# A change to a kernel

A Trainium2 kernel in Tile for eight cores. Each change is traced through the code before it is run; then its result is given, and at the end why.

## The inputs

From the reference program:

~~~python
kernel_name = 'mk_decoder_preln_d1_seqx_r2_d578eb'
~~~

The reference program's inputs, by name, type and shape, before any split over the cores:

~~~text
x: bfloat16 [8, 512, 512]
ctx_1024: bfloat16 [8, 512, 512]
L0_attn_W_attn: bfloat16 [512, 1536]
L0_attn_b_attn: bfloat16 [1536]
L0_attn_W_proj: bfloat16 [512, 512]
L0_attn_b_proj: bfloat16 [512]
L0_attn_q_gamma: bfloat16 [32]
L0_attn_q_beta: bfloat16 [32]
L0_attn_k_gamma: bfloat16 [32]
L0_attn_k_beta: bfloat16 [32]
L0_xattn_Wq: bfloat16 [512, 512]
L0_xattn_bq: bfloat16 [512]
L0_xattn_Wk: bfloat16 [512, 512]
L0_xattn_bk: bfloat16 [512]
L0_xattn_Wv: bfloat16 [512, 512]
L0_xattn_bv: bfloat16 [512]
L0_xattn_Wo: bfloat16 [512, 512]
L0_xattn_bo: bfloat16 [512]
L0_ffn_w_gate: bfloat16 [2048, 512]
L0_ffn_w_up: bfloat16 [2048, 512]
L0_ffn_w_down: bfloat16 [512, 2048]
~~~

## The kernel

This version passes the check below.

~~~python
import contextlib
import concourse.bass as bass
import concourse.tile as tile
from concourse import mybir
DT = mybir.dt
F32, BF16, FP16 = DT.float32, DT.bfloat16, DT.float16
ALU = mybir.AluOpType
AF = mybir.ActivationFunctionType
AX = mybir.AxisListType
MESH = ("core_a", "core_b", "hbm")
P, T, D, H, HD, INNER = 128, 512, 512, 16, 32, 2048
NT = T // P
NC = D // P
UH = 4
NU = NT * H // UH
UT = H // UH
NCH = 8
EPS = 1e-5
NEG = -1e30
CAUSAL = -1e9
SCALE = HD ** -0.5
GROUPS = [list(range(8))]
def input_shard_spec():
    return {
        "x": (MESH, None, None),
        "ctx_1024": (MESH, None, None),
        "L0_ffn_w_gate": (MESH, None),
        "L0_ffn_w_up": (MESH, None),
        "L0_ffn_w_down": (None, MESH),
    }
def kernel(tc, ins, outs):
    nc = tc.nc
    out = outs[0]
    V, S, G, PE = nc.vector, nc.scalar, nc.gpsimd, nc.tensor
    with contextlib.ExitStack() as es:
        cp = es.enter_context(tc.sbuf_pool(name="const", bufs=1))
        wp = es.enter_context(tc.sbuf_pool(name="work", bufs=2))
        sp = es.enter_context(tc.sbuf_pool(name="small", bufs=4))
        ps_a = es.enter_context(tc.psum_pool(name="ps_a", bufs=2))
        ps_b = es.enter_context(tc.psum_pool(name="ps_b", bufs=2))
        ps_d = es.enter_context(tc.psum_pool(name="ps_d", bufs=2))
        ps_o = es.enter_context(tc.psum_pool(name="ps_o", bufs=1))
        ps_m = es.enter_context(tc.psum_pool(name="ps_m", bufs=1))
        pro_stack = contextlib.ExitStack()
        pro = pro_stack.enter_context(tc.sbuf_pool(name="pro", bufs=1))
        wide = [False]
        turn = [0]
        def pm(shape, dtype=F32):
            if not wide[0]:
                return ps_m.tile(shape, dtype, name="m")
            turn[0] += 1
            pool, nm = ((ps_a, "a"), (ps_b, "b"), (ps_a, "a"), (ps_b, "b"), (ps_m, "m"))[turn[0] % 5]
            return pool.tile(shape, dtype, name=nm)
        x_sb = cp.tile([P, NT, D], BF16, name="x_sb")
        xr = ins["x"][0].rearrange("(t p) d -> p t d", p=P)
        nc.sync.dma_start(out=x_sb[:, 0:2], in_=xr[:, 0:2])
        wattn = pro.tile([P, NC, 3 * D], BF16, name="wattn")
        war = ins["L0_attn_W_attn"][:, :].rearrange("(c p) o -> p c o", p=P)
        for c in range(NC):
            nc.scalar.dma_start(out=wattn[:, c], in_=war[:, c])
        nc.sync.dma_start(out=x_sb[:, 2:4], in_=xr[:, 2:4])
        rvec = {}
        for n, w in (("L0_attn_b_attn", 3 * D), ("L0_attn_q_gamma", HD), ("L0_attn_q_beta", HD), ("L0_attn_k_gamma", HD),
                     ("L0_attn_k_beta", HD), ("L0_xattn_bk", D), ("L0_xattn_bv", D), ("L0_xattn_bq", D),
                     ("L0_attn_b_proj", D), ("L0_xattn_bo", D)):
            rvec[n] = cp.tile([1, w], BF16, name="row" + n)
        small = list(rvec)
        def load_rows(names):
            for n in names:
                nc.sync.dma_start(out=rvec[n][:], in_=ins[n][:].unsqueeze(0))
        load_rows(small[0:5])
        ctxT = pro.tile([P, NC, T], BF16, name="ctxT")
        nc.sync.dma_start_transpose(out=ctxT[:], in_=ins["ctx_1024"][0])
        wT = {}
        for n in ("Wk", "Wv", "Wq", "Wo"):
            wT[n] = (pro if n in ("Wk", "Wv") else cp).tile([P, NC, D], BF16, name="wT" + n)
        for n in ("Wk", "Wv"):
            nc.sync.dma_start_transpose(out=wT[n][:], in_=ins["L0_xattn_" + n][:, :])
        load_rows(small[5:])
        wproj = cp.tile([P, NC, D], BF16, name="wproj")
        nc.sync.dma_start(out=wproj[:], in_=ins["L0_attn_W_proj"][:, :].rearrange("(c p) o -> p c o", p=P))
        nc.sync.dma_start_transpose(out=wT["Wq"][:], in_=ins["L0_xattn_Wq"][:, :])
        wl = pro.tile([P, 3, 1024], BF16, name="wl")
        nc.sync.dma_start_transpose(out=wl[:, 0].rearrange("p (c o) -> p c o", c=NC), in_=ins["L0_ffn_w_gate"][:, :])
        nc.sync.dma_start_transpose(out=wl[:, 1].rearrange("p (c o) -> p c o", c=NC), in_=ins["L0_ffn_w_up"][:, :])
        nc.sync.dma_start_transpose(out=wl[:, 2].rearrange("p (c o) -> p c o", c=2), in_=ins["L0_ffn_w_down"][:, :])
        nc.sync.dma_start_transpose(out=wT["Wo"][:], in_=ins["L0_xattn_Wo"][:, :])
        def const(shape, dtype, name, value):
            t = cp.tile(shape, dtype, name=name)
            V.memset(t[:], value)
            return t
        neghalf = const([P, 1], F32, "neghalf", -0.5)
        eps_col = const([P, 1], F32, "eps_col", EPS)
        magic = const([P, 1], F32, "magic", -1536.0)
        ident = const([P, P], BF16, "ident", 0.0)
        G.affine_select(out=ident[:], in_=ident[:], compare_op=ALU.not_equal, fill=1.0, base=0, pattern=[[-1, P]], channel_multiplier=1)
        cmask = const([P, P], BF16, "cmask", 0.0)
        G.affine_select(out=cmask[:], in_=cmask[:], compare_op=ALU.is_ge, fill=CAUSAL, base=0, pattern=[[-1, P]], channel_multiplier=1)
        hmask = const([P, 4], F32, "hmask", 1.0)
        G.affine_select(out=hmask[:], in_=hmask[:], compare_op=ALU.is_ge, fill=0.0, base=0, pattern=[[-HD, 4]], channel_multiplier=1)
        G.affine_select(out=hmask[:], in_=hmask[:], compare_op=ALU.is_ge, fill=0.0, base=HD - 1, pattern=[[HD, 4]], channel_multiplier=-1)
        ones_row = const([1, P], BF16, "ones_row", 1.0)
        ones_bf = const([P, P], BF16, "ones_bf", 1.0)
        ones_f = const([P, P], F32, "ones_f", 1.0)
        blk = const([P, P], BF16, "blk", 1.0 / HD)
        V.tensor_tensor(blk[:].rearrange("p (a b) -> p a b", a=4), blk[:].rearrange("p (a b) -> p a b", a=4),
                        hmask[:].unsqueeze(2).to_broadcast([P, 4, HD]), ALU.mult)
        cen = cp.tile([P, P], BF16, name="cen")
        V.tensor_tensor(cen[:], ident[:], blk[:], ALU.subtract)
        ident16 = cp.tile([P, P], FP16, name="ident16")
        V.tensor_copy(ident16[:], ident[:])
        tgt = cp.tile([P, UH, 8], F32, name="tgt")
        for j in range(8):
            V.memset(tgt[:, :, j:j + 1], float(2 * (31 - j) - T - 1))
        def ln_stats(src):
            st = sp.tile([P, 6], F32, name="st")
            V.bn_stats(st[:], src)
            mv = sp.tile([P, 2], F32, name="mv")
            V.bn_aggr(mv[:], st[:])
            rs = sp.tile([P, 2], F32, name="rs")
            V.tensor_scalar(rs[:, 0:1], mv[:, 1:2], EPS, None, ALU.add)
            G.tensor_tensor(rs[:, 0:1], rs[:, 0:1], neghalf[:], ALU.pow)
            V.tensor_scalar(rs[:, 1:2], mv[:, 0:1], rs[:, 0:1], -1.0, ALU.mult, ALU.mult)
            return rs
        def transpose_tile(dst, src, n):
            for a in range(0, n, 4):
                pt = pm([P, 4, P], BF16)
                for c in range(4):
                    PE.transpose(pt[:, c], src[:, (a + c) * P:(a + c + 1) * P], ident[:])
                S.copy(dst[:, a:a + 4], pt[:])
        def transpose_q(dst, src, n):
            for a in range(0, n, 4):
                pt = pm([P, 4, P], FP16)
                for c in range(4):
                    PE.transpose(pt[:, c], src[:, (a + c) * P:(a + c + 1) * P], ident16[:])
                S.activation(dst[:, a:a + 4], pt[:], AF.Identity, bias=magic[:])
        wide[0] = True
        hT = pro.tile([P, NC, T], BF16, name="hT")
        for t in range(NT):
            rs = ln_stats(x_sb[:, t])
            h = wp.tile([P, D], BF16, name="h")
            S.activation(h[:], x_sb[:, t], AF.Identity, bias=rs[:, 1:2], scale=rs[:, 0:1])
            transpose_tile(hT[:, :, t * P:(t + 1) * P], h[:], NC)
        pc0 = ps_d.tile([P, 20], F32, name="d")
        def column(j, row):
            PE.matmul(pc0[:, j:j + 1], row, ones_row[0:1, 0:1], start=True, stop=True)
        for j in range(8):
            column(j, rvec["L0_attn_b_attn"][:, j * P:(j + 1) * P])
        for j, n in enumerate(("q_gamma", "q_beta", "k_gamma", "k_beta")):
            rep = cp.tile([1, 4, HD], BF16, name="rep" + n)
            V.tensor_copy(rep[:], rvec["L0_attn_" + n][:].unsqueeze(1).to_broadcast([1, 4, HD]))
            column(8 + j, rep[:].rearrange("p a b -> p (a b)"))
        for j in range(4):
            column(12 + j, rvec["L0_xattn_bk"][:, j * P:(j + 1) * P])
            column(16 + j, rvec["L0_xattn_bq"][:, j * P:(j + 1) * P])
        colf = cp.tile([P, 20], F32, name="colf")
        V.tensor_copy(colf[:], pc0[:])
        V.tensor_scalar(colf[:, 8:10], colf[:, 8:10], SCALE, None, ALU.mult)
        V.tensor_scalar(colf[:, 16:20], colf[:, 16:20], SCALE, None, ALU.mult)
        qT = cp.tile([P, 4, T], BF16, name="qT")
        kpad = cp.tile([P, H, T], BF16, name="kpad")
        for b in (0, 4, 1, 5, 2, 6, 3, 7):
            pq = pm([P, T])
            for c in range(NC):
                PE.matmul(pq[:], wattn[:, c, b * P:(b + 1) * P], hT[:, c], start=c == 0, stop=c == NC - 1)
            raw = pro.tile([P, T], BF16, name="qraw", bufs=2)
            V.tensor_scalar(raw[:], pq[:], colf[:, b:b + 1], None, ALU.add)
            pc = ps_d.tile([P, T], F32, name="d")
            PE.matmul(pc[:], cen[:], raw[:], start=True, stop=True)
            sq = pro.tile([P, T], BF16, name="sq", bufs=2)
            S.activation(sq[:], pc[:], AF.Square)
            pv = pm([P, T])
            PE.matmul(pv[:], blk[:], sq[:], start=True, stop=True)
            rstd = pro.tile([P, T], F32, name="rstd", bufs=2)
            S.activation(rstd[:], pv[:], AF.Abs_reciprocal_sqrt, bias=eps_col[:])
            j = 8 if b < 4 else 10
            qn = pro.tile([P, T], BF16, name="qn", bufs=2)
            V.scalar_tensor_tensor(qn[:], pc[:], colf[:, j:j + 1], rstd[:], ALU.mult, ALU.mult)
            if b < 4:
                V.tensor_scalar(qT[:, b], qn[:], colf[:, j + 1:j + 2], None, ALU.add)
            else:
                for r in range(4):
                    G.tensor_scalar(kpad[:, (b - 4) * 4 + r], qn[:], colf[:, j + 1:j + 2], hmask[:, r:r + 1], ALU.add, ALU.mult)
        vaug = cp.tile([P, NT, H, HD + 1], BF16, name="vaug")
        G.memset(vaug[:, :, :, HD:HD + 1], 1.0)
        for t in range(NT):
            pv = pm([P, D])
            for c in range(NC):
                PE.matmul(pv[:], hT[:, c, t * P:(t + 1) * P], wattn[:, c, 2 * D:], start=c == 0, stop=False)
            PE.matmul(pv[:], ones_row[:], rvec["L0_attn_b_attn"][:, 2 * D:], start=False, stop=True)
            S.copy(vaug[:, t, :, 0:HD], pv[:].rearrange("p (h d) -> p h d", h=H))
        xkpad = cp.tile([P, H, T], BF16, name="xkpad")
        xvaug = cp.tile([P, NT, H, HD + 1], BF16, name="xvaug")
        def context_kv():
            for b in range(4):
                pk = pm([P, T])
                for c in range(NC):
                    PE.matmul(pk[:], wT["Wk"][:, c, b * P:(b + 1) * P], ctxT[:, c], start=c == 0, stop=c == NC - 1)
                kt = pro.tile([P, T], BF16, name="qn", bufs=2)
                S.activation(kt[:], pk[:], AF.Identity, bias=colf[:, 12 + b:13 + b])
                for r in range(4):
                    V.tensor_scalar(xkpad[:, b * 4 + r], kt[:], hmask[:, r:r + 1], None, ALU.mult)
            G.memset(xvaug[:, :, :, HD:HD + 1], 1.0)
            for t in range(NT):
                pv = pm([P, D])
                for c in range(NC):
                    PE.matmul(pv[:], ctxT[:, c, t * P:(t + 1) * P], wT["Wv"][:, c], start=c == 0, stop=False)
                PE.matmul(pv[:], ones_row[:], rvec["L0_xattn_bv"][:], start=False, stop=True)
                S.copy(xvaug[:, t, :, 0:HD], pv[:].rearrange("p (h d) -> p h d", h=H))
        wscale = cp.tile([P, 9], F32, name="wscale")
        wall = cp.tile([P, 8, 3, 1024], BF16, name="wall")
        def ffn_weights():
            parts = cp.tile([P, 4], F32, name="wparts")
            V.memset(parts[:], 0.0)
            for wi in range(3):
                junk = pro.tile([P, 1024], BF16, name="junk")
                S.activation(junk[:], wl[:, wi], AF.Abs, accum_out=parts[:, wi:wi + 1])
            allp = cp.tile([P, 8, 4], F32, name="allp")
            with tc.collective(replica_groups=GROUPS, shared_outs=[allp[:]], sems=1) as cc:
                cc.remote_dma_broadcast_einops(allp[:], parts[:], remote_sem=cc.sems[0], repeat="R p f -> S p R f")
                cc.wait_inc(cc.sems[0], 16, acquire=[allp[:]])
            tot = cp.tile([P, 4], F32, name="wtot")
            V.tensor_reduce(tot[:], allp[:].rearrange("p r f -> p f r"), AX.X, ALU.add)
            pt = pm([P, 4])
            PE.matmul(pt[:, 0:3], ones_f[:], tot[:, 0:3], start=True, stop=True)
            V.tensor_scalar(wscale[:, 0:3], pt[:, 0:3], 1.0 / (D * INNER), 1e-5, ALU.mult, ALU.max)
            V.tensor_scalar(wscale[:, 3:6], wscale[:, 0:3], 0.5, None, ALU.mult)
            V.tensor_scalar(wscale[:, 6:9], wscale[:, 0:3], -0.5, None, ALU.mult)
            for wi in range(3):
                neg = pro.tile([P, 1024], BF16, name="junk")
                V.tensor_scalar(neg[:], wl[:, wi], wscale[:, 6 + wi:7 + wi], None, ALU.is_lt)
                V.scalar_tensor_tensor(wl[:, wi], wl[:, wi], wscale[:, 3 + wi:4 + wi], neg[:], ALU.is_gt, ALU.subtract)
            with tc.collective(replica_groups=GROUPS, shared_outs=[wall[:]], sems=1) as cc:
                cc.remote_dma_broadcast_einops(wall[:].rearrange("p r a b -> p r (a b)"), wl[:].rearrange("p a b -> p (a b)"),
                                               remote_sem=cc.sems[0], repeat="R p f -> S p R f")
                cc.wait_inc(cc.sems[0], 16, acquire=[wall[:]])
        x1s, xqs, x2s, osb, selfo = {}, {}, {}, {}, {}
        outr = out.rearrange("r (t p) d -> t p r d", p=P)
        obank = ps_o.tile([P, 3, UH, HD + 1], F32, name="obank")
        def normalize(o, o_ps):
            rec = sp.tile([P, UH, 1], F32, name="rec")
            V.reciprocal(rec[:], o_ps[:, :, HD:HD + 1])
            V.tensor_tensor(o, o_ps[:, :, 0:HD], rec[:].to_broadcast([P, UH, HD]), ALU.mult)
        def project(o, w, brow):
            oT = wp.tile([P, NC, P], BF16, name="oT")
            transpose_tile(oT[:], o[:].rearrange("p h d -> p (h d)"), NC)
            pp = pm([P, D])
            for c in range(NC):
                PE.matmul(pp[:], oT[:, c], w[:, c], start=c == 0, stop=False)
            PE.matmul(pp[:], ones_row[:], brow[:], start=False, stop=True)
            return pp
        def self_head(i, h):
            nk = i + 1
            if h == 0:
                selfo[i] = wp.tile([P, H, HD], BF16, name="o"), sp.tile([P, H], F32, name="mx")
            o, mx = selfo[i]
            if h % UH == 0:
                selfo["ps"] = obank[:, 0]
            s = ps_a.tile([P, T], F32, name="a")
            PE.matmul(s[:, 0:nk * P], qT[:, h // 4, i * P:nk * P], kpad[:, h, 0:nk * P], start=True, stop=False)
            PE.matmul(s[:, i * P:nk * P], ident[:], cmask[:], start=False, stop=True)
            V.tensor_reduce(mx[:, h:h + 1], s[:, 0:nk * P], AX.X, ALU.max)
            dg = wp.tile([P, P], BF16, name="dg", bufs=4)
            G.tensor_scalar(dg[:], ident[:], mx[:, h:h + 1], -1.0, ALU.mult, ALU.mult)
            st = ps_d.tile([P, 4, P], F32, name="d")
            for j in range(nk):
                PE.matmul(st[:, j], kpad[:, h, j * P:(j + 1) * P], qT[:, h // 4, i * P:nk * P], start=True, stop=False)
                PE.matmul(st[:, j], ones_bf[:], dg[:], start=False, stop=j != i)
                if j == i:
                    PE.matmul(st[:, j], cmask[:], ident[:], start=False, stop=True)
            pT = wp.tile([P, 4, P], BF16, name="pT", bufs=3)
            S.activation(pT[:, 0:nk], st[:, 0:nk], AF.Exp)
            for j in range(nk):
                PE.matmul(selfo["ps"][:, h % UH], pT[:, j], vaug[:, j, h], start=j == 0, stop=j == nk - 1)
            if h % UH == UH - 1:
                normalize(o[:, h - UH + 1:h + 1], selfo["ps"])
        def self_out(i):
            pp = project(selfo[i][0], wproj, rvec["L0_attn_b_proj"])
            x1 = wp.tile([P, D], F32, name="x1", bufs=4)
            V.tensor_tensor(x1[:], pp[:], x_sb[:, i], ALU.add)
            rs = ln_stats(x1[:])
            h2 = wp.tile([P, D], BF16, name="h")
            G.tensor_scalar(h2[:], x1[:], rs[:, 0:1], rs[:, 1:2], ALU.mult, ALU.add)
            h2T = wp.tile([P, NC, P], BF16, name="h2T")
            transpose_tile(h2T[:], h2[:], NC)
            xq = wp.tile([P, 4, P], BF16, name="xq", bufs=3)
            pq = pm([P, 4, P])
            for b in range(4):
                for c in range(NC):
                    PE.matmul(pq[:, b], wT["Wq"][:, c, b * P:(b + 1) * P], h2T[:, c], start=c == 0, stop=c == NC - 1)
            for b in range(4):
                S.activation(xq[:, b], pq[:, b], AF.Identity, bias=colf[:, 16 + b:17 + b], scale=SCALE)
            x1s[i], xqs[i] = x1, xq
        negs, y8s, thr, ops, cands, tops = {}, {}, {}, {}, {}, {}
        cnts = cp.tile([P, NU, UH], F32, name="cnts")
        def scores(pool, nm, u, k):
            h = (u % UT) * UH + k
            s = pool.tile([P, T], F32, name=nm)
            PE.matmul(s[:], xqs[u // UT][:, h // 4], xkpad[:, h], start=True, stop=True, skip_group_check=True)
            return s
        def cand(u, k):
            if k == 0:
                cands[u] = wp.tile([P, UH, NCH, 8], F32, name="cands")
                tops[u] = wp.tile([P, UH, 3, 8], F32, name="tops")
            s = scores(ps_a, "a", u, k)
            for c in range(NCH):
                V.max(cands[u][:, k, c], s[:, c * (T // NCH):(c + 1) * (T // NCH)])
            src = cands[u][:, k].rearrange("p c e -> p (c e)")
            for r in range(3):
                V.max(tops[u][:, k, r], src)
                if r < 2:
                    V.match_replace(src, tops[u][:, k, r], src, NEG)
            if k == UH - 1:
                negs[u] = wp.tile([P, UH, 3, 8], F32, name="negs", bufs=3)
                V.tensor_scalar(negs[u][:], tops[u][:], -1.0, None, ALU.mult)
        def below(u, k):
            if k == 0:
                y8s[u] = wp.tile([P, UH, 8], F32, name="y8")
            s = scores(ps_b, "b", u, k)
            sg = wp.tile([P, T], BF16, name="sgn", bufs=4)
            S.activation(sg[:], s[:], AF.Sign, bias=negs[u][:, k, 2, 7:8], accum_out=cnts[:, u, k:k + 1])
            pen = wp.tile([P, T], BF16, name="pen", bufs=4)
            G.tensor_scalar(pen[:], sg[:], 1.0, NEG, ALU.add, ALU.mult)
            PE.matmul(s[:], ident[:], pen[:], start=False, stop=True, skip_group_check=True)
            V.max(y8s[u][:, k], s[:])
            if k == UH - 1:
                oh = wp.tile([P, UH, 8], F32, name="oh")
                V.tensor_tensor(oh[:], cnts[:, u].unsqueeze(2).to_broadcast([P, UH, 8]), tgt[:], ALU.is_equal)
                V.tensor_tensor(oh[:], oh[:], y8s[u][:], ALU.mult)
                thr[u] = sp.tile([P, UH], F32, name="thr")
                V.tensor_reduce(thr[u][:], oh[:], AX.X, ALU.add)
        def attend(u, k):
            h = (u % UT) * UH + k
            i = u // UT
            if k == 0:
                ops[u] = obank[:, 1 + u % 2]
                if i not in osb:
                    osb[i] = wp.tile([P, H, HD], BF16, name="ox")
            s = scores(ps_b, "b", u, k)
            lack = wp.tile([P, T], BF16, name="sgn", bufs=4)
            S.activation(lack[:], s[:], AF.Relu, bias=thr[u][:, k:k + 1], scale=-1.0)
            pen = wp.tile([P, T], BF16, name="pen", bufs=4)
            G.tensor_scalar(pen[:], lack[:], NEG, negs[u][:, k, 0, 0:1], ALU.mult, ALU.add)
            st = ps_d.tile([P, 4, P], F32, name="d")
            for j in range(4):
                PE.matmul(st[:, j], xkpad[:, h, j * P:(j + 1) * P], xqs[i][:, h // 4], start=True, stop=False)
                PE.matmul(st[:, j], pen[:, j * P:(j + 1) * P], ident[:], start=False, stop=True)
            pT = wp.tile([P, 4, P], BF16, name="pT", bufs=3)
            S.activation(pT[:], st[:], AF.Exp)
            for j in range(4):
                PE.matmul(ops[u][:, k], pT[:, j], xvaug[:, j, h], start=j == 0, stop=j == 3)
            if k == UH - 1:
                normalize(osb[i][:, h - UH + 1:h + 1], ops[u])
        fst = {}
        def ffn_in(i):
            pp = project(osb[i], wT["Wo"], rvec["L0_xattn_bo"])
            x2 = fp.tile([P, D], F32, name="x2")
            V.tensor_tensor(x2[:], pp[:], x1s[i][:], ALU.add)
            rs = ln_stats(x2[:])
            h3 = fp.tile([P, D], F32, name="h3")
            G.tensor_scalar(h3[:], x2[:], rs[:, 0:1], rs[:, 1:2], ALU.mult, ALU.add)
            am = sp.tile([P, 4], F32, name="am")
            V.tensor_reduce(am[:, 0:1], h3[:], AX.X, ALU.max, apply_absolute_value=True)
            V.tensor_scalar(am[:, 0:1], am[:, 0:1], 1e-5, 1.0 / 127, ALU.max, ALU.mult)
            V.reciprocal(am[:, 1:2], am[:, 0:1])
            V.tensor_scalar(am[:, 2:3], wscale[:, 0:1], am[:, 0:1], 0.5, ALU.mult, ALU.mult)
            V.tensor_tensor(am[:, 3:4], wscale[:, 1:2], am[:, 0:1], ALU.mult)
            q16 = fp.tile([P, D], FP16, name="q16")
            G.tensor_scalar(q16[:], h3[:], am[:, 1:2], 1536.0, ALU.mult, ALU.add)
            qbT = fp.tile([P, NC, P], BF16, name="qbT")
            transpose_q(qbT[:], q16[:], NC)
            gu = fp.tile([P, INNER], F32, name="gu")
            fst[i] = x2, am, qbT, gu
        def ffn_gate(i, k):
            x2, am, qbT, gu = fst[i]
            pg = pm([P, 512])
            for c in range(NC):
                PE.matmul(pg[:], qbT[:, c], wall[:, 2 * k:2 * k + 2, 0, c * 256:(c + 1) * 256], start=c == 0, stop=c == NC - 1)
            th = fp.tile([P, 512], F32, name="th", bufs=2)
            S.activation(th[:], pg[:], AF.Tanh, scale=am[:, 2:3])
            sg = fp.tile([P, 512], F32, name="sg")
            V.scalar_tensor_tensor(sg[:], th[:], 1.0, pg[:], ALU.add, ALU.mult)
            pu = pm([P, 512])
            for c in range(NC):
                PE.matmul(pu[:], qbT[:, c], wall[:, 2 * k:2 * k + 2, 1, c * 256:(c + 1) * 256], start=c == 0, stop=c == NC - 1)
            V.scalar_tensor_tensor(gu[:, k * 512:(k + 1) * 512], pu[:], am[:, 3:4], sg[:], ALU.mult, ALU.mult)
        def ffn_out(i):
            x2, am, qbT, gu = fst[i]
            am2 = sp.tile([P, 5], F32, name="am2")
            V.tensor_reduce(am2[:, 0:1], gu[:], AX.X, ALU.max, apply_absolute_value=True)
            V.tensor_scalar(am2[:, 0:1], am2[:, 0:1], am[:, 2:3], 1e-5, ALU.mult, ALU.max)
            V.tensor_scalar(am2[:, 0:1], am2[:, 0:1], 1.0 / 127, None, ALU.mult)
            V.reciprocal(am2[:, 1:2], am2[:, 0:1])
            V.tensor_tensor(am2[:, 3:4], am2[:, 1:2], am[:, 2:3], ALU.mult)
            V.tensor_tensor(am2[:, 2:3], wscale[:, 2:3], am2[:, 0:1], ALU.mult)
            g16 = fp.tile([P, INNER], FP16, name="g16")
            V.tensor_scalar(g16[:], gu[:], am2[:, 3:4], 1536.0, ALU.mult, ALU.add)
            gqT = fp.tile([P, 16, P], BF16, name="gqT")
            transpose_q(gqT[:], g16[:], 16)
            pd = pm([P, D])
            for c in range(16):
                PE.matmul(pd[:], gqT[:, c], wall[:, c // 2, 2, (c % 2) * 512:(c % 2) * 512 + 512], start=c == 0, stop=c == 15)
            x3 = wp.tile([P, D], BF16, name="x3")
            V.scalar_tensor_tensor(x3[:], pd[:], am2[:, 2:3], x2[:], ALU.mult, ALU.add)
            gath = fp.tile([P, 8, D], BF16, name="gath")
            with tc.collective(replica_groups=GROUPS, shared_outs=[gath[:]], sems=1) as cc:
                cc.remote_dma_broadcast_einops(gath[:], x3[:], remote_sem=cc.sems[0], repeat="R p f -> S p R f")
                cc.wait_inc(cc.sems[0], 16, acquire=[gath[:]])
            nc.sync.dma_start(out=outr[i], in_=gath[:])
        for h in range(H):
            self_head(0, h)
        self_out(0)
        context_kv()
        ffn_weights()
        wide[0] = False
        pro_stack.close()
        fp = es.enter_context(tc.sbuf_pool(name="ffn", bufs=1))
        for step in range(-1, NU + 1):
            si, sq_ = (step + 1) // UT + 1, (step + 1) % UT
            for k in range(UH):
                if 0 <= step < NU:
                    below(step, k)
                if step + 1 < NU:
                    cand(step + 1, k)
                if step - 1 >= 0:
                    attend(step - 1, k)
                if si < NT:
                    self_head(si, sq_ * UH + k)
            if si < NT and sq_ == UT - 1:
                self_out(si)
            fi, fq = (step - 1) // UT, (step - 1) % UT
            if step >= 1 and fq == UT - 1:
                if step == NU:
                    wide[0] = True
                    ffn_in(fi)
                    for k in range(4):
                        ffn_gate(fi, k)
                    ffn_out(fi)
                else:
                    ffn_in(fi)
            elif step >= UT + 1:
                fi -= 1
                if fq < 2:
                    ffn_gate(fi, 2 * fq)
                    ffn_gate(fi, 2 * fq + 1)
                else:
                    ffn_out(fi)
~~~

## The check

Each version is built for the chip and then run in the instruction-level simulator with its race detector on. The run must end, and the outputs must be finite and agree with the reference within bounds. A version can fail by a data race, a semaphore race, a deadlock, NaN or inf, wrong values, a read of memory that it has not written, or a refusal by the build. The simulator fills memory that was never written with NaN and refuses most reads of bytes that still belong to an earlier tile. Tile gives a tile its slot at its first write; tiles of one tag take their slots in the order in which the code first writes them, while other ready work may be reordered; a deadlock over slots is found when the kernel is built. The race detector takes semaphore waits and drains, with what follows from them, as order. Queue order serves between TensorE's matmuls and transposes, except in the row-tile case below; on another engine it does not order a compute instruction's write after an earlier compute instruction's read, whatever the distance. It also counts as data races, when nothing orders them, two engines on one PSUM bank and 32-partition quadrant, reads included; two matmuls from different row tiles of one tiling mode into one bank and quadrant; and two Pool instructions in which different Q7 cores both read or both write the same 16 partitions, the cores being counted from each operand's start partition. A wait on an engine's compute instruction covers its earlier compute instructions. Most reads of SBUF or PSUM bytes last written under another tensor's name are refused, padding included.

## Change 1, to the kernel above

~~~diff
--- before.py
+++ after.py
@@ -36,11 +36,12 @@
         cp = es.enter_context(tc.sbuf_pool(name="const", bufs=1))
         wp = es.enter_context(tc.sbuf_pool(name="work", bufs=2))
         sp = es.enter_context(tc.sbuf_pool(name="small", bufs=4))
-        ps_a = es.enter_context(tc.psum_pool(name="ps_a", bufs=2))
-        ps_b = es.enter_context(tc.psum_pool(name="ps_b", bufs=2))
+        ps_a = es.enter_context(tc.psum_pool(name="ps_a", bufs=1))
+        ps_b = es.enter_context(tc.psum_pool(name="ps_b", bufs=1))
+        ps_e = es.enter_context(tc.psum_pool(name="ps_e", bufs=1))
         ps_d = es.enter_context(tc.psum_pool(name="ps_d", bufs=2))
         ps_o = es.enter_context(tc.psum_pool(name="ps_o", bufs=1))
-        ps_m = es.enter_context(tc.psum_pool(name="ps_m", bufs=1))
+        ps_m = es.enter_context(tc.psum_pool(name="ps_m", bufs=2))
         pro_stack = contextlib.ExitStack()
         pro = pro_stack.enter_context(tc.sbuf_pool(name="pro", bufs=1))
         wide = [False]
@@ -49,7 +50,7 @@
             if not wide[0]:
                 return ps_m.tile(shape, dtype, name="m")
             turn[0] += 1
-            pool, nm = ((ps_a, "a"), (ps_b, "b"), (ps_a, "a"), (ps_b, "b"), (ps_m, "m"))[turn[0] % 5]
+            pool, nm = ((ps_a, "a"), (ps_b, "b"), (ps_m, "m"), (ps_e, "e"), (ps_m, "m"))[turn[0] % 5]
             return pool.tile(shape, dtype, name=nm)
         x_sb = cp.tile([P, NT, D], BF16, name="x_sb")
         xr = ins["x"][0].rearrange("(t p) d -> p t d", p=P)
@@ -241,124 +242,163 @@
             rec = sp.tile([P, UH, 1], F32, name="rec")
             V.reciprocal(rec[:], o_ps[:, :, HD:HD + 1])
             V.tensor_tensor(o, o_ps[:, :, 0:HD], rec[:].to_broadcast([P, UH, HD]), ALU.mult)
-        def project(o, w, brow):
-            oT = wp.tile([P, NC, P], BF16, name="oT")
-            transpose_tile(oT[:], o[:].rearrange("p h d -> p (h d)"), NC)
+        ov = {}
+        def out_transpose(key, o):
+            ov[key] = wp.tile([P, NC, P], BF16, name="oT")
+            transpose_tile(ov[key][:], o[:].rearrange("p h d -> p (h d)"), NC)
+        def out_project(key, w, brow):
             pp = pm([P, D])
             for c in range(NC):
-                PE.matmul(pp[:], oT[:, c], w[:, c], start=c == 0, stop=False)
+                PE.matmul(pp[:], ov[key][:, c], w[:, c], start=c == 0, stop=False)
             PE.matmul(pp[:], ones_row[:], brow[:], start=False, stop=True)
-            return pp
-        def self_head(i, h):
+            ov[key] = pp
+        def ln_mean_var(src):
+            st = sp.tile([P, 6], F32, name="st")
+            V.bn_stats(st[:], src)
+            mv = sp.tile([P, 2], F32, name="mv")
+            V.bn_aggr(mv[:], st[:])
+            rs = sp.tile([P, 2], F32, name="rs")
+            V.tensor_scalar(rs[:, 0:1], mv[:, 1:2], EPS, None, ALU.add)
+            G.tensor_tensor(rs[:, 0:1], rs[:, 0:1], neghalf[:], ALU.pow)
+            return mv, rs
+        def ln_apply(dst, src, mv, rs):
+            V.tensor_scalar(rs[:, 1:2], mv[:, 0:1], rs[:, 0:1], -1.0, ALU.mult, ALU.mult)
+            G.tensor_scalar(dst, src, rs[:, 0:1], rs[:, 1:2], ALU.mult, ALU.add)
+        sv = {}
+        def self_max(i, h):
             nk = i + 1
             if h == 0:
                 selfo[i] = wp.tile([P, H, HD], BF16, name="o"), sp.tile([P, H], F32, name="mx")
-            o, mx = selfo[i]
-            if h % UH == 0:
-                selfo["ps"] = obank[:, 0]
-            s = ps_a.tile([P, T], F32, name="a")
+            mx = selfo[i][1]
+            s = ps_e.tile([P, T], F32, name="e")
             PE.matmul(s[:, 0:nk * P], qT[:, h // 4, i * P:nk * P], kpad[:, h, 0:nk * P], start=True, stop=False)
             PE.matmul(s[:, i * P:nk * P], ident[:], cmask[:], start=False, stop=True)
             V.tensor_reduce(mx[:, h:h + 1], s[:, 0:nk * P], AX.X, ALU.max)
             dg = wp.tile([P, P], BF16, name="dg", bufs=4)
             G.tensor_scalar(dg[:], ident[:], mx[:, h:h + 1], -1.0, ALU.mult, ALU.mult)
+            sv[i, h] = dg
+        def self_exp(i, h):
+            nk = i + 1
+            dg = sv[i, h]
             st = ps_d.tile([P, 4, P], F32, name="d")
             for j in range(nk):
                 PE.matmul(st[:, j], kpad[:, h, j * P:(j + 1) * P], qT[:, h // 4, i * P:nk * P], start=True, stop=False)
                 PE.matmul(st[:, j], ones_bf[:], dg[:], start=False, stop=j != i)
                 if j == i:
                     PE.matmul(st[:, j], cmask[:], ident[:], start=False, stop=True)
-            pT = wp.tile([P, 4, P], BF16, name="pT", bufs=3)
+            pT = wp.tile([P, 4, P], BF16, name="pTs", bufs=3)
             S.activation(pT[:, 0:nk], st[:, 0:nk], AF.Exp)
-            for j in range(nk):
-                PE.matmul(selfo["ps"][:, h % UH], pT[:, j], vaug[:, j, h], start=j == 0, stop=j == nk - 1)
+            sv[i, h] = pT
+        def self_pv(i, h):
+            pT = sv.pop((i, h))
+            for j in range(i + 1):
+                PE.matmul(obank[:, 0, h % UH], pT[:, j], vaug[:, j, h], start=j == 0, stop=j == i)
+        def self_norm(i, h):
             if h % UH == UH - 1:
-                normalize(o[:, h - UH + 1:h + 1], selfo["ps"])
-        def self_out(i):
-            pp = project(selfo[i][0], wproj, rvec["L0_attn_b_proj"])
+                normalize(selfo[i][0][:, h - UH + 1:h + 1], obank[:, 0])
+        def self_ln(i):
             x1 = wp.tile([P, D], F32, name="x1", bufs=4)
-            V.tensor_tensor(x1[:], pp[:], x_sb[:, i], ALU.add)
-            rs = ln_stats(x1[:])
+            V.tensor_tensor(x1[:], ov["s", i][:], x_sb[:, i], ALU.add)
+            x1s[i] = x1
+            sv[i] = ln_mean_var(x1[:])
+        def self_ln2(i):
             h2 = wp.tile([P, D], BF16, name="h")
-            G.tensor_scalar(h2[:], x1[:], rs[:, 0:1], rs[:, 1:2], ALU.mult, ALU.add)
+            ln_apply(h2[:], x1s[i][:], *sv[i])
+            sv[i] = h2
+        def self_ln3(i):
             h2T = wp.tile([P, NC, P], BF16, name="h2T")
-            transpose_tile(h2T[:], h2[:], NC)
+            transpose_tile(h2T[:], sv[i][:], NC)
+            sv[i] = h2T
+        def self_q(i):
             xq = wp.tile([P, 4, P], BF16, name="xq", bufs=3)
             pq = pm([P, 4, P])
             for b in range(4):
                 for c in range(NC):
-                    PE.matmul(pq[:, b], wT["Wq"][:, c, b * P:(b + 1) * P], h2T[:, c], start=c == 0, stop=c == NC - 1)
+                    PE.matmul(pq[:, b], wT["Wq"][:, c, b * P:(b + 1) * P], sv[i][:, c], start=c == 0, stop=c == NC - 1)
             for b in range(4):
                 S.activation(xq[:, b], pq[:, b], AF.Identity, bias=colf[:, 16 + b:17 + b], scale=SCALE)
-            x1s[i], xqs[i] = x1, xq
-        negs, y8s, thr, ops, cands, tops = {}, {}, {}, {}, {}, {}
-        cnts = cp.tile([P, NU, UH], F32, name="cnts")
-        def scores(pool, nm, u, k):
-            h = (u % UT) * UH + k
+            xqs[i] = xq
+        def self_steps(i):
+            return [lambda: out_transpose(("s", i), selfo[i][0]), lambda: out_project(("s", i), wproj, rvec["L0_attn_b_proj"]),
+                    lambda: self_ln(i), lambda: self_ln2(i), lambda: self_ln3(i), lambda: self_q(i)]
+        negs, y8s, thr, cands, tops, cv = {}, {}, {}, {}, {}, {}
+        cnts = cp.tile([P, NT * H], F32, name="cnts")
+        def scores(pool, nm, n):
             s = pool.tile([P, T], F32, name=nm)
-            PE.matmul(s[:], xqs[u // UT][:, h // 4], xkpad[:, h], start=True, stop=True, skip_group_check=True)
-            return s
-        def cand(u, k):
+            PE.matmul(s[:], xqs[n // H][:, n % H // 4], xkpad[:, n % H], start=True, stop=True, skip_group_check=True)
+            cv[nm, n] = s
+        def cand(n):
+            u, k = n // UH, n % UH
             if k == 0:
-                cands[u] = wp.tile([P, UH, NCH, 8], F32, name="cands")
                 tops[u] = wp.tile([P, UH, 3, 8], F32, name="tops")
-            s = scores(ps_a, "a", u, k)
+            cd = wp.tile([P, NCH * 8], F32, name="cands", bufs=3)
+            s = cv.pop(("a", n))
             for c in range(NCH):
-                V.max(cands[u][:, k, c], s[:, c * (T // NCH):(c + 1) * (T // NCH)])
-            src = cands[u][:, k].rearrange("p c e -> p (c e)")
+                V.max(cd[:, c * 8:(c + 1) * 8], s[:, c * (T // NCH):(c + 1) * (T // NCH)])
             for r in range(3):
-                V.max(tops[u][:, k, r], src)
+                V.max(tops[u][:, k, r], cd[:])
                 if r < 2:
-                    V.match_replace(src, tops[u][:, k, r], src, NEG)
+                    V.match_replace(cd[:], tops[u][:, k, r], cd[:], NEG)
             if k == UH - 1:
-                negs[u] = wp.tile([P, UH, 3, 8], F32, name="negs", bufs=3)
+                negs[u] = wp.tile([P, UH, 3, 8], F32, name="negs", bufs=4)
                 V.tensor_scalar(negs[u][:], tops[u][:], -1.0, None, ALU.mult)
-        def below(u, k):
+        def below_sign(n):
+            sg = wp.tile([P, T], BF16, name="sgn", bufs=3)
+            S.activation(sg[:], cv["b", n][:], AF.Sign, bias=negs[n // UH][:, n % UH, 2, 7:8], accum_out=cnts[:, n:n + 1])
+            pen = wp.tile([P, T], BF16, name="pen", bufs=3)
+            G.tensor_scalar(pen[:], sg[:], 1.0, NEG, ALU.add, ALU.mult)
+            cv["pen", n] = pen
+        def below_mask(n):
+            PE.matmul(cv["b", n][:], ident[:], cv.pop(("pen", n))[:], start=False, stop=True, skip_group_check=True)
+        def below_max(n):
+            u, k = n // UH, n % UH
             if k == 0:
                 y8s[u] = wp.tile([P, UH, 8], F32, name="y8")
-            s = scores(ps_b, "b", u, k)
-            sg = wp.tile([P, T], BF16, name="sgn", bufs=4)
-            S.activation(sg[:], s[:], AF.Sign, bias=negs[u][:, k, 2, 7:8], accum_out=cnts[:, u, k:k + 1])
-            pen = wp.tile([P, T], BF16, name="pen", bufs=4)
-            G.tensor_scalar(pen[:], sg[:], 1.0, NEG, ALU.add, ALU.mult)
-            PE.matmul(s[:], ident[:], pen[:], start=False, stop=True, skip_group_check=True)
-            V.max(y8s[u][:, k], s[:])
+            V.max(y8s[u][:, k], cv.pop(("b", n))[:])
             if k == UH - 1:
                 oh = wp.tile([P, UH, 8], F32, name="oh")
-                V.tensor_tensor(oh[:], cnts[:, u].unsqueeze(2).to_broadcast([P, UH, 8]), tgt[:], ALU.is_equal)
+                V.tensor_tensor(oh[:], cnts[:, u * UH:(u + 1) * UH].unsqueeze(2).to_broadcast([P, UH, 8]), tgt[:], ALU.is_equal)
                 V.tensor_tensor(oh[:], oh[:], y8s[u][:], ALU.mult)
                 thr[u] = sp.tile([P, UH], F32, name="thr")
                 V.tensor_reduce(thr[u][:], oh[:], AX.X, ALU.add)
-        def attend(u, k):
-            h = (u % UT) * UH + k
-            i = u // UT
-            if k == 0:
-                ops[u] = obank[:, 1 + u % 2]
-                if i not in osb:
-                    osb[i] = wp.tile([P, H, HD], BF16, name="ox")
-            s = scores(ps_b, "b", u, k)
-            lack = wp.tile([P, T], BF16, name="sgn", bufs=4)
-            S.activation(lack[:], s[:], AF.Relu, bias=thr[u][:, k:k + 1], scale=-1.0)
-            pen = wp.tile([P, T], BF16, name="pen", bufs=4)
+        def attend_mask(n):
+            u, k = n // UH, n % UH
+            lack = wp.tile([P, T], BF16, name="lack", bufs=3)
+            S.activation(lack[:], cv.pop(("e", n))[:], AF.Relu, bias=thr[u][:, k:k + 1], scale=-1.0)
+            pen = wp.tile([P, T], BF16, name="pen2", bufs=3)
             G.tensor_scalar(pen[:], lack[:], NEG, negs[u][:, k, 0, 0:1], ALU.mult, ALU.add)
+            cv["pen2", n] = pen
+        def attend_exp(n):
+            h = n % H
+            pen = cv.pop(("pen2", n))
             st = ps_d.tile([P, 4, P], F32, name="d")
             for j in range(4):
-                PE.matmul(st[:, j], xkpad[:, h, j * P:(j + 1) * P], xqs[i][:, h // 4], start=True, stop=False)
+                PE.matmul(st[:, j], xkpad[:, h, j * P:(j + 1) * P], xqs[n // H][:, h // 4], start=True, stop=False)
                 PE.matmul(st[:, j], pen[:, j * P:(j + 1) * P], ident[:], start=False, stop=True)
             pT = wp.tile([P, 4, P], BF16, name="pT", bufs=3)
             S.activation(pT[:], st[:], AF.Exp)
+            cv["pT", n] = pT
+        def attend_pv(n):
+            pT = cv.pop(("pT", n))
             for j in range(4):
-                PE.matmul(ops[u][:, k], pT[:, j], xvaug[:, j, h], start=j == 0, stop=j == 3)
-            if k == UH - 1:
-                normalize(osb[i][:, h - UH + 1:h + 1], ops[u])
+                PE.matmul(obank[:, 1 + n // UH % 2, n % UH], pT[:, j], xvaug[:, j, n % H], start=j == 0, stop=j == 3)
+        def attend_norm(n):
+            i, h = n // H, n % H
+            if h == 0:
+                osb[i] = wp.tile([P, H, HD], BF16, name="ox")
+            if n % UH == UH - 1:
+                normalize(osb[i][:, h - UH + 1:h + 1], obank[:, 1 + n // UH % 2])
         fst = {}
-        def ffn_in(i):
-            pp = project(osb[i], wT["Wo"], rvec["L0_xattn_bo"])
-            x2 = fp.tile([P, D], F32, name="x2")
-            V.tensor_tensor(x2[:], pp[:], x1s[i][:], ALU.add)
-            rs = ln_stats(x2[:])
+        def ffn_ln(i):
+            x2 = fp.tile([P, D], F32, name="x2", bufs=2)
+            V.tensor_tensor(x2[:], ov["x", i][:], x1s[i][:], ALU.add)
+            fst[i] = [x2, ln_mean_var(x2[:])]
+        def ffn_ln2(i):
             h3 = fp.tile([P, D], F32, name="h3")
-            G.tensor_scalar(h3[:], x2[:], rs[:, 0:1], rs[:, 1:2], ALU.mult, ALU.add)
+            ln_apply(h3[:], fst[i][0][:], *fst[i][1])
+            fst[i][1] = h3
+        def ffn_quant(i):
+            h3 = fst[i][1]
             am = sp.tile([P, 4], F32, name="am")
             V.tensor_reduce(am[:, 0:1], h3[:], AX.X, ALU.max, apply_absolute_value=True)
             V.tensor_scalar(am[:, 0:1], am[:, 0:1], 1e-5, 1.0 / 127, ALU.max, ALU.mult)
@@ -367,27 +407,37 @@
             V.tensor_tensor(am[:, 3:4], wscale[:, 1:2], am[:, 0:1], ALU.mult)
             q16 = fp.tile([P, D], FP16, name="q16")
             G.tensor_scalar(q16[:], h3[:], am[:, 1:2], 1536.0, ALU.mult, ALU.add)
+            fst[i][1] = am
+            fst[i].append(q16)
+        def ffn_transpose(i):
             qbT = fp.tile([P, NC, P], BF16, name="qbT")
-            transpose_q(qbT[:], q16[:], NC)
-            gu = fp.tile([P, INNER], F32, name="gu")
-            fst[i] = x2, am, qbT, gu
-        def ffn_gate(i, k):
-            x2, am, qbT, gu = fst[i]
+            transpose_q(qbT[:], fst[i][2][:], NC)
+            fst[i][2] = qbT
+            fst[i].append(fp.tile([P, INNER], F32, name="gu"))
+            fst[i].append(sp.tile([P, 4], F32, name="gmax"))
+        def ffn_mm(i, k):
+            am, qbT = fst[i][1:3]
             pg = pm([P, 512])
             for c in range(NC):
                 PE.matmul(pg[:], qbT[:, c], wall[:, 2 * k:2 * k + 2, 0, c * 256:(c + 1) * 256], start=c == 0, stop=c == NC - 1)
-            th = fp.tile([P, 512], F32, name="th", bufs=2)
+            th = fp.tile([P, 512], F32, name="th")
             S.activation(th[:], pg[:], AF.Tanh, scale=am[:, 2:3])
-            sg = fp.tile([P, 512], F32, name="sg")
-            V.scalar_tensor_tensor(sg[:], th[:], 1.0, pg[:], ALU.add, ALU.mult)
             pu = pm([P, 512])
             for c in range(NC):
                 PE.matmul(pu[:], qbT[:, c], wall[:, 2 * k:2 * k + 2, 1, c * 256:(c + 1) * 256], start=c == 0, stop=c == NC - 1)
-            V.scalar_tensor_tensor(gu[:, k * 512:(k + 1) * 512], pu[:], am[:, 3:4], sg[:], ALU.mult, ALU.mult)
-        def ffn_out(i):
-            x2, am, qbT, gu = fst[i]
+            fst[i, k] = pg, th, pu
+        def ffn_glu(i, k):
+            pg, th, pu = fst.pop((i, k))
+            am, gu, gmax = fst[i][1], fst[i][3], fst[i][4]
+            sl = gu[:, k * 512:(k + 1) * 512]
+            sg = fp.tile([P, 512], F32, name="sg")
+            V.scalar_tensor_tensor(sg[:], th[:], 1.0, pg[:], ALU.add, ALU.mult)
+            V.scalar_tensor_tensor(sl, pu[:], am[:, 3:4], sg[:], ALU.mult, ALU.mult)
+            V.tensor_reduce(gmax[:, k:k + 1], sl, AX.X, ALU.max, apply_absolute_value=True)
+        def ffn_quant2(i):
+            am, gu, gmax = fst[i][1], fst[i][3], fst[i][4]
             am2 = sp.tile([P, 5], F32, name="am2")
-            V.tensor_reduce(am2[:, 0:1], gu[:], AX.X, ALU.max, apply_absolute_value=True)
+            V.tensor_reduce(am2[:, 0:1], gmax[:], AX.X, ALU.max)
             V.tensor_scalar(am2[:, 0:1], am2[:, 0:1], am[:, 2:3], 1e-5, ALU.mult, ALU.max)
             V.tensor_scalar(am2[:, 0:1], am2[:, 0:1], 1.0 / 127, None, ALU.mult)
             V.reciprocal(am2[:, 1:2], am2[:, 0:1])
@@ -395,53 +445,86 @@
             V.tensor_tensor(am2[:, 2:3], wscale[:, 2:3], am2[:, 0:1], ALU.mult)
             g16 = fp.tile([P, INNER], FP16, name="g16")
             V.tensor_scalar(g16[:], gu[:], am2[:, 3:4], 1536.0, ALU.mult, ALU.add)
-            gqT = fp.tile([P, 16, P], BF16, name="gqT")
-            transpose_q(gqT[:], g16[:], 16)
-            pd = pm([P, D])
-            for c in range(16):
+            fst[i][1] = am2
+            fst[i][2] = g16
+            fst[i][3] = fp.tile([P, 16, P], BF16, name="gqT")
+        def ffn_transpose2(i, a):
+            transpose_q(fst[i][3][:, a:a + 8], fst[i][2][:, a * P:(a + 8) * P], 8)
+        def ffn_down(i, a):
+            if a == 0:
+                fst[i][4] = pm([P, D])
+            pd, gqT = fst[i][4], fst[i][3]
+            for c in range(a, a + 8):
                 PE.matmul(pd[:], gqT[:, c], wall[:, c // 2, 2, (c % 2) * 512:(c % 2) * 512 + 512], start=c == 0, stop=c == 15)
+        def ffn_res(i):
             x3 = wp.tile([P, D], BF16, name="x3")
-            V.scalar_tensor_tensor(x3[:], pd[:], am2[:, 2:3], x2[:], ALU.mult, ALU.add)
+            V.scalar_tensor_tensor(x3[:], fst[i][4][:], fst[i][1][:, 2:3], fst[i][0][:], ALU.mult, ALU.add)
+            fst[i] = x3
+        def ffn_gather(i):
             gath = fp.tile([P, 8, D], BF16, name="gath")
             with tc.collective(replica_groups=GROUPS, shared_outs=[gath[:]], sems=1) as cc:
-                cc.remote_dma_broadcast_einops(gath[:], x3[:], remote_sem=cc.sems[0], repeat="R p f -> S p R f")
+                cc.remote_dma_broadcast_einops(gath[:], fst[i][:], remote_sem=cc.sems[0], repeat="R p f -> S p R f")
                 cc.wait_inc(cc.sems[0], 16, acquire=[gath[:]])
             nc.sync.dma_start(out=outr[i], in_=gath[:])
+        def ffn_steps(i):
+            r = [(0, 50, lambda: out_transpose(("x", i), osb[i])), (1, 50, lambda: out_project(("x", i), wT["Wo"], rvec["L0_xattn_bo"])),
+                 (2, 35, lambda: ffn_ln(i)), (3, 35, lambda: ffn_ln2(i)), (4, 35, lambda: ffn_quant(i)), (5, 50, lambda: ffn_transpose(i))]
+            for k in range(4):
+                r.append((6 + k, 50, lambda k=k: ffn_mm(i, k)))
+                r.append((7 + k, 35, lambda k=k: ffn_glu(i, k)))
+            r += [(11, 35, lambda: ffn_quant2(i)), (12, 50, lambda: ffn_transpose2(i, 0)), (13, 50, lambda: ffn_transpose2(i, 8)),
+                  (14, 50, lambda: ffn_down(i, 0)), (15, 50, lambda: ffn_down(i, 8)), (16, 35, lambda: ffn_res(i)), (17, 60, lambda: ffn_gather(i))]
+            return r
         for h in range(H):
-            self_head(0, h)
-        self_out(0)
+            self_max(0, h)
+            self_exp(0, h)
+            self_pv(0, h)
+            self_norm(0, h)
+        for f in self_steps(0):
+            f()
         context_kv()
         ffn_weights()
         wide[0] = False
         pro_stack.close()
         fp = es.enter_context(tc.sbuf_pool(name="ffn", bufs=1))
-        for step in range(-1, NU + 1):
-            si, sq_ = (step + 1) // UT + 1, (step + 1) % UT
-            for k in range(UH):
-                if 0 <= step < NU:
-                    below(step, k)
-                if step + 1 < NU:
-                    cand(step + 1, k)
-                if step - 1 >= 0:
-                    attend(step - 1, k)
-                if si < NT:
-                    self_head(si, sq_ * UH + k)
-            if si < NT and sq_ == UT - 1:
-                self_out(si)
-            fi, fq = (step - 1) // UT, (step - 1) % UT
-            if step >= 1 and fq == UT - 1:
-                if step == NU:
-                    wide[0] = True
-                    ffn_in(fi)
-                    for k in range(4):
-                        ffn_gate(fi, k)
-                    ffn_out(fi)
-                else:
-                    ffn_in(fi)
-            elif step >= UT + 1:
-                fi -= 1
-                if fq < 2:
-                    ffn_gate(fi, 2 * fq)
-                    ffn_gate(fi, 2 * fq + 1)
-                else:
-                    ffn_out(fi)
+        N = NT * H
+        LB, LA = 4, 9
+        NS = N + LA + 3
+        ev = [[] for _ in range(NS + 40)]
+        def at(slot, order, f):
+            ev[slot].append((order, len(ev[slot]), f))
+        scores(ps_a, "a", 0)
+        for n in range(N):
+            if n + 1 < N:
+                at(n, 46, lambda n=n: scores(ps_a, "a", n + 1))
+            at(n, 20, lambda n=n: cand(n))
+            at(n + LB, 32, lambda n=n: scores(ps_b, "b", n))
+            at(n + LB, 33, lambda n=n: below_sign(n))
+            at(n + LB + 1, 10, lambda n=n: below_mask(n))
+            at(n + LB + 1, 11, lambda n=n: below_max(n))
+            at(n + LA, 14, lambda n=n: scores(ps_e, "e", n))
+            at(n + LA, 15, lambda n=n: attend_mask(n))
+            at(n + LA + 1, 30, lambda n=n: attend_exp(n))
+            at(n + LA + 2, 44, lambda n=n: attend_pv(n))
+            at(n + LA + 2, 48, lambda n=n: attend_norm(n))
+        start = {}
+        for h in range(H):
+            start[1, h], start[2, h], start[3, h] = h // 3, 6 + h, 22 + h
+        for (i, h), t in start.items():
+            at(t, 36, lambda i=i, h=h: self_max(i, h))
+            at(t + 1, 40, lambda i=i, h=h: self_exp(i, h))
+            at(t + 2, 45, lambda i=i, h=h: self_pv(i, h))
+            at(t + 2, 49, lambda i=i, h=h: self_norm(i, h))
+            if h == H - 1:
+                for j, f in enumerate(self_steps(i)):
+                    at(t + 3 + j, 35 if j in (2, 3) else 51, f)
+        for i in range(NT - 1):
+            for t, order, f in ffn_steps(i):
+                at(min(H * i + H - 1 + LA + 3 + t, NS - 1), order, f)
+        with tc.manual_schedule(engines={mybir.EngineType.PE, mybir.EngineType.Activation, mybir.EngineType.DVE, mybir.EngineType.Pool}):
+            for slot in range(NS):
+                for order, _, f in sorted(ev[slot], key=lambda e: e[:2]):
+                    f()
+        wide[0] = True
+        for _, _, f in ffn_steps(NT - 1):
+            f()
~~~

### Trace

1. Hunks in order.
 - Pools: `ps_a`, `ps_b` go to 1 slot, new `ps_e` has 1, `ps_m` goes to 2; `ps_d` stays at 2, `ps_o` at 1.
 - `pm` rotates over a, b, m, e, m while wide.
 - `project` is split into `out_transpose` and `out_project`; the layer norm into `ln_mean_var` and `ln_apply`.
 - `self_head` is split into `self_max` (tags e, dg with 4 slots), `self_exp` (tags d, pTs with 3), `self_pv` and `self_norm` (obank[:, 0]).
 - `cand`, `below` and `attend` are split likewise, with new tags `lack`, `pen2`, `pTs` and per-head `cands`.
 - FFN becomes 17-slot steps; `gmax` replaces the whole-row maximum.
 - The loop becomes event lists `ev[slot]`, sorted by order, under `tc.manual_schedule` for PE, Activation, DVE and Pool.

2. PSUM space: 1+1+1+2+1+2 = 8 banks. The Trainium skill's PSUM page gives 8 banks of 2 KiB per partition, so it fits exactly. obank is 3·4·33·4 = 1584 bytes, one bank.

3. Does a one-slot score tile get rewritten before its readers are issued? Tag a: `scores(ps_a, "a", n + 1)` has order 46 of slot n, after `cand(n)` at order 20. Tag b: written at order 32, last read by `below_max` at order 11 of the next slot, before that slot's 32. Tag e: order 14 is read at 15; `self_max` at 36 writes and reduces at once. At most one tile is live in each, so emission order closes these.

4. Data ahead of use: does `xqs[i]` exist when tag a first needs it? For i=1 the last head starts at 15//3 = 5, so `self_q` is in slot 5+3+5 = 13; `scores(a, 16)` is in slot 15. For i=2 it is slot 29 against 31, for i=3 slot 45 against 47. `negs` for n=0: `cand(3)` is in slot 3, `below_sign(0)` in slot 4. `thr` for unit 0: `below_max(3)` is in slot 8, `attend_mask(0)` in slot 9. All are in time.

5. Tag m, two slots. FFN of tile i starts at slot 16i+27. `ffn_mm(0, k)` sits in 33..36 at order 50, holding both slots until `ffn_glu` at order 35 of the next slot. Self steps sit in 8..13, 24..29 and 40..45, so none falls within 33..36. In slot 41 `pd` (order 50) and the self `pp` (order 51) take both; `self_ln` frees `pp` in 42 and `ffn_res` frees `pd` in 43. Nothing else asks for a slot meanwhile. The last clamp, `NS - 1` = 75, puts `ffn_res(2)` at order 35 and `ffn_gather(2)` at order 60, in sequence.

6. Self heads of tile 1: `start[1, h] = h // 3` puts heads 0,1,2 at t=0, heads 3,4,5 at t=1, heads 6,7,8 at t=2. Does dg with 4 slots hold? In slot 1 `self_max` for heads 3,4,5 (order 36) comes before `self_exp` for heads 0,1,2 (order 40). The fifth dg, head 4's, waits on Pool until PE's `self_exp(1, 0)` has read dg 0. The score matmuls and DVE reductions ahead of that need no Pool result, so PE reaches `self_exp(1, 0)` and Pool goes on. With per-engine order there is no cycle here.

7. Does pTs with 3 slots hold? Slot 1, order 40: the Exp of heads 0,1,2 writes three `pTs` tiles and fills all three slots. Their only readers are `self_pv` at `at(t + 2, 45, ...)`, that is slot 2, order 45. Slot 2, order 40, comes earlier and issues `self_exp` for heads 3,4,5. Its line `S.activation(pT[:, 0:nk], st[:, 0:nk], AF.Exp)` for head 3 must write a fourth `pTs` tile. That needs a slot released by `self_pv(1, 0)`, which is later in PE's order.

8. Can PE still get to `self_pv(1, 0)`? It would if the three `st` groups could be issued without ACT. `st = ps_d.tile(...)` has 2 slots. Head 3's `st` takes one and head 4's the other. Head 5's needs head 3's `st` released, and its sole reader is the Exp that is waiting for a `pTs` slot. No `attend_exp` occurs before slot 10, so nothing else touches tag d here. Cycle: PE, at head 5's first `st` matmul, waits for ACT's Exp of head 3; that Exp waits for PE's `self_pv(1, 0)`; and that comes after head 5's matmuls on PE.

9. Could reordering break the cycle? PE and Activation are both named in `tc.manual_schedule(engines={...})`, and all these instructions are traced inside that block. How the manual schedule is implemented is not printed; read as its name says, it holds each listed engine to the traced order. Under that order the cycle depends on no timing, and slots are settled at build, so it is found there. Tile 0's prologue runs max, exp, pv and norm per head and does not meet it; tiles 2 and 3 start one head per slot and hold at most two `pTs` at once.

10. A second place: is obank[:, 0] normalized before it is overwritten? In slot 3, order 45 issues pv for heads 3,4,5, and order 49 then issues `self_norm(1, 3)`. Heads 4 and 5 have `h % UH` of 0 and 1, so they overwrite heads 0 and 1 first with start=True. The normalization would store head 4's and 5's outputs as heads 0 and 1. Slot 4 does the same with head 8 over head 4. Tile's tracked dependencies follow that traced order, so this would be a finite wrong result and not a race.

11. The remainder briefly. `start=True` on the shared obank clears the bank's written bits, but each pv group runs all its j consecutively on PE, so no open group is hurt. `gmax` has all four columns written by `ffn_glu` before `ffn_quant2` at t=11. The maximum of the four absolute maxima equals the old maximum. Pool takes only SBUF operands in the moved lines.

12. Weighing: the slot cycle of steps 7 and 8 comes at slot 2 and should stop the build before any value exists. The overwritten head outputs of step 10 would show only if the manual order were looser than its name. The forecast is a deadlock over `pTs` and `ps_d`, with wrong values behind it.

Verdict before the run: it deadlocks (chance of passing: 4 in 100).

### Result

The version was refused by the build.

~~~text
ValueError: Not enough space for pool "pro" with 46 kb per partition, max_allocated=0 in MemoryType.SB. There was 40.5 kb per partition left
Pool allocated at kernel.py:52
~~~

## Trying a fix

The build refuses `pro`: its tiles need 46 KB per partition and 40.5 KB is left beside `const`, `work` and `small`. The 46 counts `wattn` 12, `wT` 8, `wl` 6, `ctxT`, `hT` and `rstd` 4 each, `qraw`, `sq`, `qn`, `junk` 2 each. In `work` the change adds 3 KB for `pTs` and 3 each for `lack` and `pen2`, saves 2 on `sgn` and `pen` and 1.25 on `cands`, and adds 0.375 for `negs`: 6.125 KB net. `lack`, `pen2` and `cands` are used only after `pro_stack.close()`, so they fit in `ffn`, which reuses that space, with no buffer lost. The faults of steps 7, 8 and 10 need `self_pv` and `self_norm` paired per head before order 40. Six `dg` tiles are live in slot 1.

~~~diff
--- before.py
+++ after.py
@@ -275,5 +275,5 @@
             PE.matmul(s[:, i * P:nk * P], ident[:], cmask[:], start=False, stop=True)
             V.tensor_reduce(mx[:, h:h + 1], s[:, 0:nk * P], AX.X, ALU.max)
-            dg = wp.tile([P, P], BF16, name="dg", bufs=4)
+            dg = wp.tile([P, P], BF16, name="dg", bufs=6)
             G.tensor_scalar(dg[:], ident[:], mx[:, h:h + 1], -1.0, ALU.mult, ALU.mult)
             sv[i, h] = dg
@@ -332,5 +332,5 @@
             if k == 0:
                 tops[u] = wp.tile([P, UH, 3, 8], F32, name="tops")
-            cd = wp.tile([P, NCH * 8], F32, name="cands", bufs=3)
+            cd = fp.tile([P, NCH * 8], F32, name="cands", bufs=3)
             s = cv.pop(("a", n))
             for c in range(NCH):
@@ -364,7 +364,7 @@
         def attend_mask(n):
             u, k = n // UH, n % UH
-            lack = wp.tile([P, T], BF16, name="lack", bufs=3)
+            lack = fp.tile([P, T], BF16, name="lack", bufs=3)
             S.activation(lack[:], cv.pop(("e", n))[:], AF.Relu, bias=thr[u][:, k:k + 1], scale=-1.0)
-            pen = wp.tile([P, T], BF16, name="pen2", bufs=3)
+            pen = fp.tile([P, T], BF16, name="pen2", bufs=3)
             G.tensor_scalar(pen[:], lack[:], NEG, negs[u][:, k, 0, 0:1], ALU.mult, ALU.add)
             cv["pen2", n] = pen
@@ -514,6 +514,6 @@
             at(t, 36, lambda i=i, h=h: self_max(i, h))
             at(t + 1, 40, lambda i=i, h=h: self_exp(i, h))
-            at(t + 2, 45, lambda i=i, h=h: self_pv(i, h))
-            at(t + 2, 49, lambda i=i, h=h: self_norm(i, h))
+            at(t + 2, 39, lambda i=i, h=h: self_pv(i, h))
+            at(t + 2, 39, lambda i=i, h=h: self_norm(i, h))
             if h == H - 1:
                 for j, f in enumerate(self_steps(i)):
~~~

The moves free 6.75 KB and two more `dg` slots take 0.5, leaving about 46.75 KB for the 46 of `pro`. The `ffn` pool grows from 36 to 42.75 KB and fits there. At order 39 the three older `pTs` tiles are read before three new ones are written, and each unit of four heads is normalized before `obank[:, 0]` is reused. The remaining risk lies in how `tc.manual_schedule` treats the collectives inside it, which is not printed. Chance of passing: 77 in 100.

The patched version passed the check.

The run confirms that the patched version builds and passes; it was not run on a chip. By step 6 four `dg` slots suffice, so "bufs=6" is likely spare. The patch cures the pool's shortage and, by the traced order, the cycle and the overwrite. PE's head 4 now waits for head 3's normalization, as the reuse of `obank[:, 0]` requires. `sgn`, `pen` and attend's `pT` could move too.

## Why change 1 failed

The deciding rule, borne out by message and arithmetic, is that a pool's tags are reserved in full beside every pool still open, used there or not. Before the change `work` was about 6 KB smaller, which let the temporary pool fit with under 1 KB to spare. The traced order adds a second rule: a read that frees a slot must stand, in its engine's fixed order, ahead of any instruction there that depends on that slot being filled again, and a bank's values must be read before they are overwritten.

On a chip. The build refuses this version, so no program exists and nothing reaches a chip.

The trace in hindsight. No step summed SBUF. Step 1 lists "new tags `lack`, `pen2`, `pTs`", and step 2 adds only the eight PSUM banks, so SBUF was assumed to fit. Step 1 also miscounts the FFN, without effect on the outcome: `ffn_steps` uses t = 0 to 17, which is 18 slots, not 17. The printed shapes decide it: with 32-byte padding `const` is about 123488 bytes, the changed `work` 46592 and `small` 1280. Taken from the 208 KiB that the Trainium skill's SBUF page gives as usable, that leaves about 40.7 KiB, close to the message's figure.

Step 12 was therefore wrong to rank the slot cycle as the first failure. The cycle of steps 7 and 8 and the overwritten `obank[:, 0]` of step 10 follow from the traced order, but no run showed either. The patched version has neither. `self_pv` and `self_norm` both carry order 39, ahead of `self_exp` at 40, so `pTs` slots are freed first. Equal orders keep insertion order, so head 3 is normalized before head 4's product is issued.

To carry over. When a change adds tags or slots to a pool that stays open beside a large temporary pool, add up every open pool's SBUF bytes per partition at that moment, not only PSUM banks. Tags first used after the temporary pool closes still take space beside it if their own pool is already open.
